# A change to a kernel

A Trainium2 kernel in raw Bass. Each change is traced through the code before it is run; then its result is given, and at the end why.

## The inputs

From the reference program:

~~~python
kernel_name = 'mk_adj_resnorm_d4_adj_r2_21c3e9'
~~~

The reference program's inputs, by name, type and shape:

~~~text
x: float32 [8192, 128]
adj: int32 [8192, 8192]
L0_gnn_a: float32 [256, 1]
L1_gnn_W_fc: float32 [128, 128]
L1_gnn_b_fc: float32 [128]
L1_gnn_w_att: float32 [256]
L1_gnn_b_att: float32 []
L2_gnn_W_w: float32 [128, 128]
L2_gnn_W_b: float32 [128]
L2_gnn_a: float32 [256, 1]
L3_gnn_W: float32 [128, 128]
L3_gnn_a: float32 [256, 1]
~~~

## The kernel

This version passes the check below. Parts that the changes do not touch are left out, as marked.

~~~python
from contextlib import ExitStack
import concourse.bass as bass
from concourse import mybir
P = 128
D = 128
TILES = 4
W = TILES * P
CHUNKS = 8
PB = 2 * CHUNKS
PCOLS = PB * P
RING = 8
QB = 4
QUADS = PB // QB
LAYERS = 4
AHEAD = 1
SLOPE = [0.01, None, 0.2, 0.2]
EPS = 1e-5
KAPPA = 8.0
CAP = 78.0
VC = D + 1
DL = D - 1
ALU = mybir.AluOpType
ACT = mybir.ActivationFunctionType
AX = mybir.AxisListType
# ... lines 25 to 27 left out
U8 = mybir.dt.uint8
U16 = mybir.dt.uint16
I32 = mybir.dt.int32
RMAX = bass.bass_isa.ReduceOp.max
class Chain:
    def __init__(self, engine, semaphore):
        self.engine, self.semaphore, self.at = engine, semaphore, 0
    def then(self, instruction):
        instruction.then_inc(self.semaphore, 1)
        self.at = self.at + 1
        self.engine.wait_ge(self.semaphore, self.at)
def gat4(nc, x, adj, a0, w1, b1, a1, w2, b2, a2, w3, a3, out):
    N = x.shape[0]
    NB = N // P
    S = NB // TILES
    PARTS = NB // PB
    NC = NB // 2
    TAIL = [6, 6, 6, 9]
    with ExitStack() as ctx:
        def sb(name, shape, dt, stack=ctx):
            return stack.enter_context(nc.sbuf_tensor(name, shape, dt))
        def sem(name):
            return ctx.enter_context(nc.semaphore(name))
        X = sb("X", [P, NB, D], F32)
        mask = sb("mask", [P, PARTS, TILES * PCOLS], U8)
        ident = sb("ident", [P, P], F32)
        ones = sb("ones", [P, P], F32)
        zeros = sb("zeros", [P, W], BF16)
        Wl = {1: sb("W1", [P, D], F32), 2: sb("W2", [P, D], F32), 3: sb("W3", [P, D], F32)}
        acol = {l: sb(f"acol{l}", [P, 2], F32) for l in (1, 2, 3)}
        arows = {l: sb(f"arows{l}", [P, 2, D], F32) for l in (1, 2, 3)}
        Wnat = {l: sb(f"Wnat{l}", [P, VC], F32) for l in (1, 2, 3)}
        bias_rows = {1: sb("bias1", [P, D], F32), 2: sb("bias2", [P, D], F32)}
        bcol = sb("bcol", [P, 1], F32)
        bdot = sb("bdot", [P, 2], F32)
        beta = sb("beta", [P, 1], F32)
        scores = sb("scores", [P, NB, 2], F32)
        tcol = sb("tcol", [P, NB], F32)
# ... lines 66 to 68 left out
        w_low = sb("w_low", [P, NB], F32)
        ones_r = sb("ones_r", [P, P], F32R)
        tpart = sb("tpart", [P, 1], F32)
        tmax = sb("tmax", [P, 1], F32)
        sbias = sb("sbias", [P, 1], F32)
        ccol = sb("ccol", [P, NB], F32)
        vcol = sb("vcol", [P, NB], F32)
        xsums = sb("xsums", [P, TILES, D], F32)
        xtot = sb("xtot", [P, 1], F32)
        xrows = sb("xrows", [P, P], F32)
        mean = sb("mean", [P, D], F32)
# ... lines 80 to 82 left out
        G = sb("G", [P, TILES, D], F32)
        Z = sb("Z", [P, TILES, D], F32)
# ... lines 85 to 91 left out
        Xnew = sb("Xnew", [P, TILES, D], F32)
        aggr = sb("aggr", [P, W], F32)
        with ExitStack() as stack:
# ... lines 95 to 98 left out
            avec = sb("avec", [P, 2, P], F32, stack)
            WT = sb("WT", [P, D], F32, stack)
            bcols = sb("bcols", [P, P], F32, stack)
            adj_in = sb("adj_in", [P, TILES, PCOLS], I32, stack)
            bytes_in = sb("bytes_in", [P, TILES, PCOLS], U8, stack)
# ... lines 104 to 114 left out
        ps = ctx.enter_context(nc.psum_tensor("ps", [P, 8, 512], F32))
        scratch = nc.dram_tensor("mask_scratch", (S, PARTS, P, TILES * PCOLS), U8, kind="Internal").ap()
        x_loaded = [sem(f"x_loaded{k}") for k in range(4)]
# ... lines 118 to 122 left out
        ident_zeroed = sem("ident_zeroed")
        ident_made = sem("ident_made")
        fills_made = sem("fills_made")
        w_turned = sem("w_turned")
        w_turn_kept = sem("w_turn_kept")
        avec_made = sem("avec_made")
        arows_summed = sem("arows_summed")
        arows_kept = sem("arows_kept")
        bias_scored = sem("bias_scored")
        wnat_made = sem("wnat_made")
        piece_positive = sem("piece_positive")
        piece_compared = sem("piece_compared")
        piece_signed = sem("piece_signed")
        piece_turned = sem("piece_turned")
        piece_kept = sem("piece_kept")
        pair_made = sem("pair_made")
# ... lines 139 to 153 left out
        x_new = sem("x_new")
        x_kept = sem("x_kept")
        scored = sem("scored")
        x_added = sem("x_added")
        tpart_made = sem("tpart_made")
        tmax_made = sem("tmax_made")
        exponents_made = sem("exponents_made")
        exps_made = sem("exps_made")
        xsums_zeroed = sem("xsums_zeroed")
        x_summed = sem("x_summed")
        xrows_made = sem("xrows_made")
        mean_summed = sem("mean_summed")
        mean_kept = sem("mean_kept")
# ... lines 167 to 170 left out
        y0_more = sem("y0_more")
# ... lines 172 to 179 left out
        w_spread = sem("w_spread")
        w_kept = sem("w_kept")
        vec_step = sem("vec_step")
        dve_waited = sem("dve_waited")
        act_waited = sem("act_waited")
        sp_waited = sem("sp_waited")
        x_v = x.rearrange("(c p b) d -> p c (b d)", p=P, b=QB)
# ... lines 187 to 192 left out
        def sums0(slot):
            return ps[:, bass.ds(2 * slot, 2), :].rearrange("p k (t e) -> p (k t) e", t=2)
        def sumsT(slot):
            return ps[:, bass.ds(slot, 1), :].rearrange("p k i -> p (k i)")
        NAT = ps[:, 2:4, :].rearrange("p k (t e) -> p (k t) e", t=2)
        X_SUM = ps[:, 3, 0:1]
        def mean_bank(l):
            return 4 if l else 0
        def mean_of(l):
            return ps[:, mean_bank(l), 0:D] if l else mean[:, :]
        HAS_S = (0, 2, 3)
# ... lines 204 to 212 left out
        def w_count(l, s):
            return s_before[l] + s
        def split_count(l, s, c):
            return ((l - 2) * S + s) * NC + c
# ... lines 217 to 220 left out
        def _(sp):
            def load_piece(s, m, t):
                g = s * PARTS + m
                if not (isinstance(g, int) and g == 0):
                    if t == TILES - 1:
                        sp.wait_ge(piece_signed, g)
                    else:
                        sp.wait_ge(piece_compared, (g - 1) * (TILES - 1) + t + 1)
                sp.dma_start(adj_in[:, t, :], adj_v[s, t, m]).then_inc(adj_loaded[t], 16)
            xq = NB // QB // 4
            for k in range(4):
# ... lines 232 to 235 left out
            def superblock0(s, last):
                for m in range(PARTS):
                    for t in range(TILES):
                        if m + 1 < PARTS:
                            load_piece(s, m + 1, t)
                        elif not last:
                            load_piece(s + 1, 0, t)
                    sp.wait_ge(piece_kept, TILES * (s * PARTS + m + 1))
                    sp.sem_inc(sp_waited, 1)
                    sp.dma_start(scratch[s, m].bitcast(I32), words[:, m, :]).then_inc(mask_saved[m], 16)
            with sp.Fori(0, S - 1) as s:
                superblock0(s, False)
            superblock0(S - 1, True)
            def load_part(l, s, m):
# ... lines 250 to 263 left out
        def _(pool):
# ... lines 265 to 270 left out
            def norm(l, s):
                pool.wait_ge(moments_made, 2 * (l * S + s + 1))
                nc.gpsimd.tensor_tensor(rstd[:, :], spread[:, :], power[:, :], ALU.pow).then_inc(rstd_made, 1)
                pool.wait_ge(rstd_made, l * S + s + 1)
                nc.gpsimd.tensor_tensor(shift[:, :], minus[:, :], rstd[:, :], ALU.mult).then_inc(norm_ready, 1)
            def low_w(n, columns):
                pool.wait_ge(w_high_made, n + 1)
                nc.gpsimd.tensor_tensor(w_low[:, columns], wcol[:, columns], w_high[:, columns].bitcast(F32),
                                        ALU.subtract).then_inc(w_low_made, 1)
            def add_x(l, s, rows):
                n = (l + 1) * S + s
                pool.wait_ge(x_added, n) if not (isinstance(n, int) and n == 0) else None
                nc.gpsimd.tensor_tensor(xsums[:, :, :], xsums[:, :, :], rows, ALU.add).then_inc(x_added, 1)
            def add_new(l, s):
                pool.wait_ge(x_new, l * S + s + 1)
                add_x(l, s, Xnew[:, :, :])
            def zero_sums(l):
                pool.wait_ge(x_summed, l + 1)
                nc.gpsimd.memset(xsums[:, :, :], 0.0).then_inc(xsums_zeroed, 1)
                pool.wait_ge(xsums_zeroed, l + 2)
            def low_weights(l, s, c):
                pool.wait_ge(high_made, split_count(l, s, c + 1))
                nc.gpsimd.tensor_tensor(split_lo[:, c % RING, :], split[:, c % RING, :],
                                        split_hi[:, c % RING, :].bitcast(F32), ALU.subtract).then_inc(low_made, 1)
# ... lines 295 to 310 left out
                        norm(l, s - 1)
                    if c == 3 * CHUNKS and not first and l < LAYERS - 1:
                        add_new(l, s - 1)
            nc.gpsimd.memset(xsums[:, :, :], 0.0).then_inc(xsums_zeroed, 1)
            pool.wait_ge(xsums_zeroed, 1)
            def add_input(q):
                pool.wait_ge(x_loaded[4 * q // S], 16)
                add_x(-1, q, X[:, TILES * q:TILES * (q + 1), :])
            for q in range(S // 2):
                add_input(q)
            for l in range(LAYERS):
                pool.wait_ge(tpart_made, l + 1)
                nc.gpsimd.partition_all_reduce(tmax[:, :], tpart[:, :], P, RMAX).then_inc(tmax_made, 1)
                if l == 0:
                    low_w(0, slice(0, TILES))
                elif l > 1:
                    low_w(S + l - 2, slice(0, NB))
                if l:
                    for q in range(S if l == 1 else AHEAD):
                        low_values(l, q)
                if l == 0:
                    for q in range(S // 2, S):
                        add_input(q)
                    for m in range(1, PARTS):
                        pool.wait_ge(exps_made, 1)
                        b = slice(PB * m, PB * (m + 1))
                        nc.gpsimd.tensor_tensor(
                            y[:, b, 0:D], X[:, b, :],
                            vcol[:, b].rearrange("p (q a) -> p q a", a=1).broadcast_to([P, PB, D]),
                            ALU.mult).then_inc(y0_more, 1)
                if l < LAYERS - 1:
                    zero_sums(l)
                if l == 0:
# ... lines 344 to 363 left out
        def _(act):
# ... lines 365 to 376 left out
                act.dma_start(bcol[:, :], b2.rearrange("(d a) -> d a", a=1)).then_inc(consts_loaded, 16)
            for l, w in ((1, w1), (2, w2), (3, w3)):
                act.dma_start(Wnat[l][:, 0:D], w[DL:D, :].broadcast_to([P, D])).then_inc(consts_loaded, 16)
            def sign_piece(s, m):
                g = s * PARTS + m
                t = TILES - 1
                act.wait_ge(adj_loaded[t], 16 * (g + 1))
                nc.scalar.activation(adj_in[:, t, :].bitcast(F32), adj_in[:, t, :], ACT.Relu)\
                    .then_inc(piece_positive, 1)
                if not (isinstance(g, int) and g == 0):
                    act.wait_ge(piece_turned, TILES * g)
                act.wait_ge(piece_positive, g + 1)
                nc.scalar.activation(bytes_in[:, t, :], adj_in[:, t, :].bitcast(F32), ACT.Sign)\
                    .then_inc(piece_signed, 1)
            def keep_piece(s, m, t):
                n = (s * PARTS + m) * TILES + t
                act.wait_ge(piece_turned, n + 1)
                if t == 0 and not (isinstance(s, int) and s == 0):
                    act.wait_ge(pair_made, ((s - 1) * PARTS + m + 1) * CHUNKS)
                    act.wait_ge(mask_saved[m], 16 * s)
                nc.scalar.activation(halves[:, m, t, :], ps[:, 4 + t, :].bitcast(U16), ACT.Copy)\
                    .then_inc(piece_kept, 1)
# ... lines 399 to 440 left out
            def between(l):
                if l:
                    act.wait_ge(x_kept, 16 * (l * S + 1))
                act.wait_ge(exponents_made, l + 1)
                if l != 1:
                    nc.scalar.activation(ccol[:, :], ccol[:, :], ACT.Exp)
                    if l:
                        nc.scalar.activation(wcol[:, :], wcol[:, :], ACT.Exp, scale=1.0 - SLOPE[l])\
                            .then_inc(w_made, 1)
                        act.wait_ge(w_made, S + l - 1)
                        nc.scalar.activation(w_high[:, :], wcol[:, :], ACT.Copy).then_inc(w_high_made, 1)
                nc.scalar.activation(vcol[:, :], vcol[:, :], ACT.Exp).then_inc(exps_made, 1)
                act.wait_ge(exps_made, l + 1)
                if l in HAS_S:
                    make_diag(l, 0)
                if l == 0:
                    nc.scalar.activation(y[:, :, D], vcol[:, :], ACT.Copy).then_inc(y0_made, 1)
                if l == 0:
                    keep_w(l, 0)
                if l == 0:
                    sign_piece(0, 0)
                    for t in range(TILES):
                        keep_piece(0, 0, t)
                if l == 0:
                    act.wait_ge(mean_summed, 1)
                    nc.scalar.activation(mean[:, :], ps[:, mean_bank(0), 0:D], ACT.Copy).then_inc(mean_kept, 1)
                    sign_piece(0, 1)
                    return
                for q in range(S if l == 1 else AHEAD):
                    high_values(l, q)
# ... lines 471 to 479 left out
            def normalise(l, s):
                act.wait_ge(norm_ready, l * S + s + 1)
                if l < LAYERS - 1:
                    act.wait_ge(scored, (l + 1) * S + s)
                    act.wait_ge(x_added, (l + 1) * S + s)
                act.wait_ge(x_kept, 16 * (l * S + s + 1))
                for t in range(TILES):
                    last = nc.scalar.activation(Xnew[:, t, :], Z[:, t, :], ACT.Identity,
# ... lines 488 to 492 left out
                else:
                    act.dma_start(out_v[s], Xnew[:, :, :].rearrange("p b d -> p (b d)"))\
                        .then_inc(x_kept, 16)
            def superblock0(s, first, last):
                for m in range(PARTS):
                    if m + 1 < PARTS or not last:
                        for t in range(TILES):
                            keep_piece(s if m + 1 < PARTS else s + 1, (m + 1) % PARTS, t)
                    if m + 2 < PARTS or not last:
                        sign_piece(s if m + 2 < PARTS else s + 1, (m + 2) % PARTS)
                    if m == 1 and not last:
                        make_diag(0, s + 1)
                    if m == 2 and not last:
                        keep_w(0, s + 1)
                    if m == 1 and not first:
                        normalise(0, s - 1)
# ... lines 509 to 551 left out
        def _(pe):
            pe.sem_inc(pair_free, RING)
            def turn_piece(s, m, t):
                g = s * PARTS + m
                if t == TILES - 1:
                    pe.wait_ge(piece_signed, g + 1)
                else:
                    pe.wait_ge(piece_compared, g * (TILES - 1) + t + 1)
                if not (isinstance(g, int) and g == 0):
                    pe.wait_ge(piece_kept, (g - 1) * TILES + t + 1)
                for c in range(QUADS):
                    last = pe.transpose(ps[:, 4 + t, c * P:(c + 1) * P],
                                        bytes32[:, t, c * P:(c + 1) * P], ident[:, :])
                last.then_inc(piece_turned, 1)
            pe.wait_ge(ident_made, 1)
            def make_constants():
                pe.wait_ge(consts_loaded, 16 * 12)
                for l in (1, 2, 3):
                    if l > 1:
                        pe.wait_ge(w_turn_kept, l - 1)
                    pe.transpose(ps[:, 2, 0:P], Wl[l][:, :], ident[:, :]).then_inc(w_turned, 1)
                    pe.wait_ge(w_turn_kept, l)
                    pe.wait_ge(avec_made, 2 * l)
                    if l > 1:
                        pe.wait_ge(arows_kept, l - 1)
                    for h in range(2):
                        pe.matmul(ps[:, 1, h * D:(h + 1) * D], avec[:, h, :], WT[:, :], start=True, stop=True)\
                            .then_inc(arows_summed, 1)
                pe.wait_ge(fills_made, 3)
                pe.matmul(ps[:, 0, 0:2], bcols[:, :], acol[2][:, :], start=True, stop=True).then_inc(bias_scored, 1)
                pe.wait_ge(arows_kept, 3)
            def spread_w(l, s):
                n = w_count(l, s)
                pe.wait_ge(diag_made, n + 1)
                if l == 0 and not (isinstance(n, int) and n == 0):
                    pe.wait_ge(w_kept, n)
                if isinstance(n, int) and n == 0:
                    pe.wait_ge(ones_cast, 1)
                for part in range(2):
                    last = pe.matmul(w_sums(l, s), ones_r[:, :],
                                     w_diag[:, part, :, :].rearrange("p t i -> p (t i)"),
                                     start=part == 0, stop=part == 1)
                last.then_inc(w_spread, 1)
            def between(l):
                if l == 0:
                    spread_w(0, 0)
                    for t in range(TILES - 1):
                        turn_piece(0, 0, t)
                    pe.wait_ge(w_kept, 1)
                    make_constants()
                    turn_piece(0, 0, TILES - 1)
                pe.wait_ge(x_added, (l + 1) * S)
                for t in range(TILES):
                    last = pe.matmul(X_SUM, xsums[:, t, :], ones[:, 0:1], start=t == 0, stop=t == TILES - 1)
                last.then_inc(x_summed, 1)
                pe.wait_ge(xrows_made, l + 1)
                if l == 1:
                    pe.wait_ge(piece_kept, TILES * PARTS * S)
                of_mean = pe.matmul(ps[:, mean_bank(l), 0:D], xrows[:, :], Wl[l][:, :] if l else ident[:, :],
                                    start=True, stop=l not in bias_rows)
                if l in bias_rows:
                    of_mean = pe.matmul(ps[:, mean_bank(l), 0:D], ident[:, :], bias_rows[l][:, :],
                                        start=False, stop=True)
                of_mean.then_inc(mean_summed, 1)
                if l > 1:
                    spread_w(l, 0)
                if l == 0:
                    pe.wait_ge(y0_made, 2)
                    pe.wait_ge(mean_kept, 1)
            def superblock0(s, slot, first, last):
                if not (isinstance(s, int) and s < 2):
                    pe.wait_ge(scored, S + s - 1)
                for k in range(2):
                    pe.matmul(sums0(slot)[:, 2 * k:2 * k + 2, 0:VC], zeros[:, 0:P], zeros[:, 0:2 * VC],
                              start=True, stop=False, skip_group_check=True)
                for m in range(PARTS):
                    end = m == PARTS - 1
                    if first and m:
                        pe.wait_ge(y0_more, m)
                    for c in range(CHUNKS):
                        pe.wait_ge(pair_made, s * NC + CHUNKS * m + c + 1)
                        for b in range(2):
                            for t in range(TILES):
                                mm = pe.matmul(sums0(slot)[:, t, 0:VC], pair[:, c % RING, b, t * P:(t + 1) * P],
                                               y[:, PB * m + 2 * c + b, :], start=False,
                                               stop=end and c == CHUNKS - 1 and b == 1, skip_group_check=True)
                        mm.then_inc(pair_free, 1)
                        if m == 3 and c == 0 and not last:
                            pe.wait_ge(w_kept, s + 2)
                        if c < TILES and (not end or not last):
                            turn_piece(s if not end else s + 1, (m + 1) % PARTS, c)
                        if m == 2 and c == CHUNKS - 1 and not last:
                            pe.wait_ge(piece_kept, TILES * (s * PARTS + 3) + 1)
                            spread_w(0, s + 1)
            def natural_sums(l, s):
                pe.wait_ge(aggr_kept, (l - 1) * S + s + 1)
                if not (isinstance(s, int) and s == 0 and l == 1):
                    pe.wait_ge(sums_read, l * S + s)
# ... lines 650 to 704 left out
        def _(dve):
            chain = Chain(dve, vec_step)
            nc.vector.memset(ones[:, :], 1.0).then_inc(fills_made, 1)
            nc.vector.memset(zeros[:, :], 0.0).then_inc(fills_made, 1)
            dve.wait_ge(fills_made, 1)
            nc.vector.tensor_copy(ones_r[:, :], ones[:, :]).then_inc(ones_cast, 1)
            def compare_piece(s, m, t):
                g = s * PARTS + m
                dve.wait_ge(adj_loaded[t], 16 * (g + 1))
                if not (isinstance(g, int) and g == 0):
                    dve.wait_ge(piece_turned, (g - 1) * TILES + t + 1)
                nc.vector.tensor_scalar(bytes_in[:, t, :], adj_in[:, t, :], 0.0, None, ALU.is_gt)\
                    .then_inc(piece_compared, 1)
            def score_rows(l, s, t, rows, which=None):
                if t == 0 and not (isinstance(s, int) and s == 0 and l == 0):
                    dve.wait_ge(scored, l * S + s)
# ... lines 721 to 739 left out
                                            tmax[:, 0:1], CAP / (1.0 - SLOPE[0]), ALU.add, ALU.min)\
                        .then_inc(w_asked, 1)
            def make_constants():
                dve.wait_ge(consts_loaded, 16 * 12)
                dve.wait_ge(fills_made, 2)
                nc.vector.tensor_scalar(bcols[:, :], ones[:, :], bcol[:, 0:1], None, ALU.mult).then_inc(fills_made, 1)
                nc.vector.memset(beta[:, :], 0.0).then_inc(fills_made, 1)
                for l in (1, 2, 3):
                    dve.wait_ge(w_turned, l)
                    if l > 1:
                        dve.wait_ge(arows_summed, 2 * (l - 1))
                    nc.vector.tensor_copy(WT[:, :], ps[:, 2, 0:P]).then_inc(w_turn_kept, 1)
                    for h in range(2):
                        nc.vector.tensor_scalar(avec[:, h, :], ones[:, :], acol[l][:, h:h + 1], None, ALU.mult)\
                            .then_inc(avec_made, 1)
                    dve.wait_ge(arows_summed, 2 * l)
                    nc.vector.tensor_copy(arows[l][:, :, :].rearrange("p h k -> p (h k)"), ps[:, 1, 0:2 * D])\
                        .then_inc(arows_kept, 1)
                dve.wait_ge(bias_scored, 1)
                dve.wait_ge(fills_made, 4)
                chain.then(nc.vector.tensor_copy(bdot[:, :], ps[:, 0, 0:2]))
                dve.wait_ge(ident_made, 1)
                for l in (1, 2, 3):
                    chain.then(nc.vector.tensor_tensor(Wnat[l][:, 0:D], Wl[l][:, :], Wnat[l][:, 0:D], ALU.subtract))
                    nc.vector.tensor_copy(Wnat[l][:, D:VC], ident[:, DL:D]).then_inc(wnat_made, 1)
                for l in bias_rows:
                    nc.vector.scalar_tensor_tensor(Wnat[l][:, 0:D], bias_rows[l][:, :], ident[:, DL:D],
                                                   Wnat[l][:, 0:D], ALU.mult, ALU.add).then_inc(wnat_made, 1)
                dve.wait_ge(wnat_made, 5)
                chain.then(nc.vector.tensor_tensor(beta[:, :], bdot[:, 0:1], bdot[:, 1:2], ALU.add))
            def between(l):
                dve.wait_ge(scored, (l + 1) * S)
                nc.vector.tensor_reduce(tpart[:, :], scores[:, :, 1], AX.X, ALU.max).then_inc(tpart_made, 1)
                dve.wait_ge(tmax_made, l + 1)
                chain.then(nc.vector.tensor_scalar(tcol[:, :], scores[:, :, 1], tmax[:, 0:1], None, ALU.subtract))
                if l != 1:
                    chain.then(nc.vector.tensor_scalar(ccol[:, :], tcol[:, :], -(1.0 - SLOPE[l]), CAP,
                                                       ALU.mult, ALU.min))
                    if l == 2:
                        chain.then(nc.vector.tensor_tensor(sbias[:, :], tmax[:, :], beta[:, :], ALU.add))
                    if l:
                        guard = sbias if l == 2 else tmax
                        chain.then(nc.vector.tensor_scalar(wcol[:, :], scores[:, :, 0], guard[:, 0:1],
                                                           CAP / (1.0 - SLOPE[l]), ALU.add, ALU.min))
                nc.vector.tensor_scalar(vcol[:, :], tcol[:, :], KAPPA, None, ALU.subtract)\
                    .then_inc(exponents_made, 1)
                if l == 0:
                    for t in range(TILES):
                        score_s(0, t)
                    dve.wait_ge(exps_made, 1)
                    nc.vector.tensor_tensor(y[:, 0:PB, 0:D], X[:, 0:PB, :],
                                            vcol[:, 0:PB].rearrange("p (q a) -> p q a", a=1).broadcast_to([P, PB, D]),
                                            ALU.mult).then_inc(y0_made, 1)
                    for t in range(TILES - 1):
                        compare_piece(0, 0, t)
                    make_constants()
                dve.wait_ge(x_summed, l + 1)
                chain.then(nc.vector.tensor_copy(xtot[:, :], X_SUM))
                if l:
                    dve.wait_ge(mean_summed, l)
                nc.vector.tensor_scalar(xrows[:, :], ones[:, :], xtot[:, 0:1], 1.0 / N, ALU.mult, ALU.mult)\
                    .then_inc(xrows_made, 1)
                dve.wait_ge(exps_made, l + 1)
                if l > 1:
                    v = vcol[:, :].rearrange("p (c b) -> p c b", b=2)
                    nc.vector.tensor_copy(y_full[:, :, DL], v[:, :, 0])
                    nc.vector.tensor_tensor(y_full[:, :, 0:DL],
                                            X[:, :, :].rearrange("p (c b) d -> p c b d", b=2)[:, :, 0, 0:DL],
                                            v[:, :, 0:1].broadcast_to([P, NC, DL]), ALU.mult)\
                        .then_inc(y_full_made, 1)
# ... lines 810 to 884 left out
            def superblock(l, s, slot, first, last, base):
                for m in range(PARTS):
# ... lines 887 to 891 left out
                    if behind:
                        stages = tail(l, s - 1, 1 - slot, base + (s - 1) * TAIL[l])
                    dve.wait_ge(*loaded)
                    for c in range(CHUNKS):
                        if l == 0 and c < TILES - 1 and (m + 1 < PARTS or not last):
                            compare_piece(s if m + 1 < PARTS else s + 1, (m + 1) % PARTS, c)
                        step(l, s, slot, m, c, c % RING)
                        if l == 0 and m == 0 and c < TILES and not last:
                            score_s(s + 1, c)
                        if behind:
                            next(stages, None)
# ... lines 903 to 921 left out
_INS = ["x", "adj", "L0_gnn_a", "L1_gnn_W_fc", "L1_gnn_b_fc", "L1_gnn_w_att", "L2_gnn_W_w", "L2_gnn_W_b",
        "L2_gnn_a", "L3_gnn_W", "L3_gnn_a"]
def kernel(**inputs):
# ... lines 925 to 930 left out
    for name in _INS:
# ... lines 932 to 935 left out
        args.append(nc.dram_tensor(f"in_{name}_dram", a.shape, _mybir.dt.from_np(a.dtype), kind="ExternalInput").ap())
    n, d = inputs["x"].shape
    args.append(nc.dram_tensor("out_0_dram", (n, d), _mybir.dt.float32, kind="ExternalOutput").ap())
# ... lines 939 to 942 left out
~~~

## The check

Each version is built for the chip and then run in the instruction-level simulator with its race detector on. The run must end, and the outputs must be finite and agree with the reference within bounds. A version can fail by a data race, a semaphore race, a deadlock, NaN or inf, wrong values, a read of memory that it has not written, or a refusal by the build. The simulator fills memory that was never written with NaN and refuses most reads of bytes that still belong to an earlier tile.

## Change 1, to the kernel above

~~~diff
--- before.py
+++ after.py
@@ -13,6 +13,9 @@
 QUADS = PB // QB
 LAYERS = 4
 AHEAD = 1
+COMPARED = 2
+SQUASHED = TILES - COMPARED
+STEEP = 100.0
 SLOPE = [0.01, None, 0.2, 0.2]
 EPS = 1e-5
 KAPPA = 8.0
@@ -28,7 +31,6 @@
 U8 = mybir.dt.uint8
 U16 = mybir.dt.uint16
 I32 = mybir.dt.int32
-RMAX = bass.bass_isa.ReduceOp.max
 class Chain:
     def __init__(self, engine, semaphore):
         self.engine, self.semaphore, self.at = engine, semaphore, 0
@@ -59,6 +61,7 @@
         Wnat = {l: sb(f"Wnat{l}", [P, VC], F32) for l in (1, 2, 3)}
         bias_rows = {1: sb("bias1", [P, D], F32), 2: sb("bias2", [P, D], F32)}
         bcol = sb("bcol", [P, 1], F32)
+        half = sb("half", [P, 1], F32)
         bdot = sb("bdot", [P, 2], F32)
         beta = sb("beta", [P, 1], F32)
         scores = sb("scores", [P, NB, 2], F32)
@@ -69,6 +72,7 @@
         w_low = sb("w_low", [P, NB], F32)
         ones_r = sb("ones_r", [P, P], F32R)
         tpart = sb("tpart", [P, 1], F32)
+        tdiag = sb("tdiag", [P, P], F32)
         tmax = sb("tmax", [P, 1], F32)
         sbias = sb("sbias", [P, 1], F32)
         ccol = sb("ccol", [P, NB], F32)
@@ -123,6 +127,7 @@
         ident_zeroed = sem("ident_zeroed")
         ident_made = sem("ident_made")
         fills_made = sem("fills_made")
+        half_made = sem("half_made")
         w_turned = sem("w_turned")
         w_turn_kept = sem("w_turn_kept")
         avec_made = sem("avec_made")
@@ -130,9 +135,9 @@
         arows_kept = sem("arows_kept")
         bias_scored = sem("bias_scored")
         wnat_made = sem("wnat_made")
-        piece_positive = sem("piece_positive")
         piece_compared = sem("piece_compared")
-        piece_signed = sem("piece_signed")
+        piece_first = sem("piece_first")
+        piece_squashed = sem("piece_squashed")
         piece_turned = sem("piece_turned")
         piece_kept = sem("piece_kept")
         pair_made = sem("pair_made")
@@ -155,8 +160,8 @@
         x_kept = sem("x_kept")
         scored = sem("scored")
         x_added = sem("x_added")
-        tpart_made = sem("tpart_made")
-        tmax_made = sem("tmax_made")
+        tdiag_made = sem("tdiag_made")
+        tparts_spread = sem("tparts_spread")
         exponents_made = sem("exponents_made")
         exps_made = sem("exps_made")
         xsums_zeroed = sem("xsums_zeroed")
@@ -180,6 +185,8 @@
         w_spread = sem("w_spread")
         w_kept = sem("w_kept")
         vec_step = sem("vec_step")
+        const_step = sem("const_step")
+        bias_kept = sem("bias_kept")
         dve_waited = sem("dve_waited")
         act_waited = sem("act_waited")
         sp_waited = sem("sp_waited")
@@ -196,8 +203,11 @@
             return ps[:, bass.ds(slot, 1), :].rearrange("p k i -> p (k i)")
         NAT = ps[:, 2:4, :].rearrange("p k (t e) -> p (k t) e", t=2)
         X_SUM = ps[:, 3, 0:1]
+        T_SPREAD = ps[:, 5, 2 * P:3 * P]
         def mean_bank(l):
-            return 4 if l else 0
+            return 4 if l else 3
+        def mean_sums(l):
+            return ps[:, mean_bank(l), 0:D] if l else ps[:, mean_bank(0), P:P + D]
         def mean_of(l):
             return ps[:, mean_bank(l), 0:D] if l else mean[:, :]
         HAS_S = (0, 2, 3)
@@ -222,10 +232,13 @@
             def load_piece(s, m, t):
                 g = s * PARTS + m
                 if not (isinstance(g, int) and g == 0):
-                    if t == TILES - 1:
-                        sp.wait_ge(piece_signed, g)
+                    if t >= COMPARED:
+                        if isinstance(g, int) and g == 1:
+                            sp.wait_ge(piece_first, t - COMPARED + 1)
+                        else:
+                            sp.wait_ge(piece_squashed, (g - 2) * SQUASHED + t - COMPARED + 1)
                     else:
-                        sp.wait_ge(piece_compared, (g - 1) * (TILES - 1) + t + 1)
+                        sp.wait_ge(piece_compared, (g - 1) * COMPARED + t + 1)
                 sp.dma_start(adj_in[:, t, :], adj_v[s, t, m]).then_inc(adj_loaded[t], 16)
             xq = NB // QB // 4
             for k in range(4):
@@ -243,7 +256,8 @@
                     sp.wait_ge(piece_kept, TILES * (s * PARTS + m + 1))
                     sp.sem_inc(sp_waited, 1)
                     sp.dma_start(scratch[s, m].bitcast(I32), words[:, m, :]).then_inc(mask_saved[m], 16)
-            with sp.Fori(0, S - 1) as s:
+            superblock0(0, False)
+            with sp.Fori(1, S - 1) as s:
                 superblock0(s, False)
             superblock0(S - 1, True)
             def load_part(l, s, m):
@@ -277,17 +291,16 @@
                 pool.wait_ge(w_high_made, n + 1)
                 nc.gpsimd.tensor_tensor(w_low[:, columns], wcol[:, columns], w_high[:, columns].bitcast(F32),
                                         ALU.subtract).then_inc(w_low_made, 1)
-            def add_x(l, s, rows):
-                n = (l + 1) * S + s
-                pool.wait_ge(x_added, n) if not (isinstance(n, int) and n == 0) else None
-                nc.gpsimd.tensor_tensor(xsums[:, :, :], xsums[:, :, :], rows, ALU.add).then_inc(x_added, 1)
             def add_new(l, s):
-                pool.wait_ge(x_new, l * S + s + 1)
-                add_x(l, s, Xnew[:, :, :])
+                n = l * S + s
+                pool.wait_ge(x_new, n + 1)
+                if not (isinstance(n, int) and n == 0):
+                    pool.wait_ge(x_added, n)
+                nc.gpsimd.tensor_tensor(xsums[:, :, :], xsums[:, :, :], Xnew[:, :, :], ALU.add).then_inc(x_added, 1)
             def zero_sums(l):
                 pool.wait_ge(x_summed, l + 1)
                 nc.gpsimd.memset(xsums[:, :, :], 0.0).then_inc(xsums_zeroed, 1)
-                pool.wait_ge(xsums_zeroed, l + 2)
+                pool.wait_ge(xsums_zeroed, l + 1)
             def low_weights(l, s, c):
                 pool.wait_ge(high_made, split_count(l, s, c + 1))
                 nc.gpsimd.tensor_tensor(split_lo[:, c % RING, :], split[:, c % RING, :],
@@ -311,16 +324,7 @@
                         norm(l, s - 1)
                     if c == 3 * CHUNKS and not first and l < LAYERS - 1:
                         add_new(l, s - 1)
-            nc.gpsimd.memset(xsums[:, :, :], 0.0).then_inc(xsums_zeroed, 1)
-            pool.wait_ge(xsums_zeroed, 1)
-            def add_input(q):
-                pool.wait_ge(x_loaded[4 * q // S], 16)
-                add_x(-1, q, X[:, TILES * q:TILES * (q + 1), :])
-            for q in range(S // 2):
-                add_input(q)
             for l in range(LAYERS):
-                pool.wait_ge(tpart_made, l + 1)
-                nc.gpsimd.partition_all_reduce(tmax[:, :], tpart[:, :], P, RMAX).then_inc(tmax_made, 1)
                 if l == 0:
                     low_w(0, slice(0, TILES))
                 elif l > 1:
@@ -328,16 +332,6 @@
                 if l:
                     for q in range(S if l == 1 else AHEAD):
                         low_values(l, q)
-                if l == 0:
-                    for q in range(S // 2, S):
-                        add_input(q)
-                    for m in range(1, PARTS):
-                        pool.wait_ge(exps_made, 1)
-                        b = slice(PB * m, PB * (m + 1))
-                        nc.gpsimd.tensor_tensor(
-                            y[:, b, 0:D], X[:, b, :],
-                            vcol[:, b].rearrange("p (q a) -> p q a", a=1).broadcast_to([P, PB, D]),
-                            ALU.mult).then_inc(y0_more, 1)
                 if l < LAYERS - 1:
                     zero_sums(l)
                 if l == 0:
@@ -377,17 +371,13 @@
                 act.dma_start(bcol[:, :], b2.rearrange("(d a) -> d a", a=1)).then_inc(consts_loaded, 16)
             for l, w in ((1, w1), (2, w2), (3, w3)):
                 act.dma_start(Wnat[l][:, 0:D], w[DL:D, :].broadcast_to([P, D])).then_inc(consts_loaded, 16)
-            def sign_piece(s, m):
+            def squash_piece(s, m, t):
                 g = s * PARTS + m
-                t = TILES - 1
                 act.wait_ge(adj_loaded[t], 16 * (g + 1))
-                nc.scalar.activation(adj_in[:, t, :].bitcast(F32), adj_in[:, t, :], ACT.Relu)\
-                    .then_inc(piece_positive, 1)
                 if not (isinstance(g, int) and g == 0):
-                    act.wait_ge(piece_turned, TILES * g)
-                act.wait_ge(piece_positive, g + 1)
-                nc.scalar.activation(bytes_in[:, t, :], adj_in[:, t, :].bitcast(F32), ACT.Sign)\
-                    .then_inc(piece_signed, 1)
+                    act.wait_ge(piece_turned, TILES * (g - 1) + t + 1)
+                nc.scalar.activation(bytes_in[:, t, :], adj_in[:, t, :], ACT.Sigmoid, bias=half[:, :], scale=STEEP)\
+                    .then_inc(piece_squashed, 1)
             def keep_piece(s, m, t):
                 n = (s * PARTS + m) * TILES + t
                 act.wait_ge(piece_turned, n + 1)
@@ -458,13 +448,14 @@
                 if l == 0:
                     keep_w(l, 0)
                 if l == 0:
-                    sign_piece(0, 0)
+                    act.wait_ge(half_made, 1)
                     for t in range(TILES):
                         keep_piece(0, 0, t)
                 if l == 0:
                     act.wait_ge(mean_summed, 1)
-                    nc.scalar.activation(mean[:, :], ps[:, mean_bank(0), 0:D], ACT.Copy).then_inc(mean_kept, 1)
-                    sign_piece(0, 1)
+                    nc.scalar.activation(mean[:, :], mean_sums(0), ACT.Copy).then_inc(mean_kept, 1)
+                    for t in range(COMPARED, TILES):
+                        squash_piece(0, 1, t)
                     return
                 for q in range(S if l == 1 else AHEAD):
                     high_values(l, q)
@@ -481,7 +472,8 @@
                 act.wait_ge(norm_ready, l * S + s + 1)
                 if l < LAYERS - 1:
                     act.wait_ge(scored, (l + 1) * S + s)
-                    act.wait_ge(x_added, (l + 1) * S + s)
+                    if not (isinstance(s, int) and l * S + s == 0):
+                        act.wait_ge(x_added, l * S + s)
                 act.wait_ge(x_kept, 16 * (l * S + s + 1))
                 for t in range(TILES):
                     last = nc.scalar.activation(Xnew[:, t, :], Z[:, t, :], ACT.Identity,
@@ -493,13 +485,20 @@
                 else:
                     act.dma_start(out_v[s], Xnew[:, :, :].rearrange("p b d -> p (b d)"))\
                         .then_inc(x_kept, 16)
+            def values0(m):
+                for k in range(PB * m, PB * (m + 1)):
+                    done = nc.scalar.activation(y[:, k, 0:D], X[:, k, :], ACT.Identity, scale=vcol[:, k:k + 1])
+                done.then_inc(y0_more, 1)
             def superblock0(s, first, last):
                 for m in range(PARTS):
+                    if first and m + 1 < PARTS:
+                        values0(m + 1)
                     if m + 1 < PARTS or not last:
                         for t in range(TILES):
                             keep_piece(s if m + 1 < PARTS else s + 1, (m + 1) % PARTS, t)
                     if m + 2 < PARTS or not last:
-                        sign_piece(s if m + 2 < PARTS else s + 1, (m + 2) % PARTS)
+                        for t in range(COMPARED, TILES):
+                            squash_piece(s if m + 2 < PARTS else s + 1, (m + 2) % PARTS, t)
                     if m == 1 and not last:
                         make_diag(0, s + 1)
                     if m == 2 and not last:
@@ -553,10 +552,12 @@
             pe.sem_inc(pair_free, RING)
             def turn_piece(s, m, t):
                 g = s * PARTS + m
-                if t == TILES - 1:
-                    pe.wait_ge(piece_signed, g + 1)
+                if t >= COMPARED and isinstance(g, int) and g == 0:
+                    pe.wait_ge(piece_first, t - COMPARED + 1)
+                elif t >= COMPARED:
+                    pe.wait_ge(piece_squashed, (g - 1) * SQUASHED + t - COMPARED + 1)
                 else:
-                    pe.wait_ge(piece_compared, g * (TILES - 1) + t + 1)
+                    pe.wait_ge(piece_compared, g * COMPARED + t + 1)
                 if not (isinstance(g, int) and g == 0):
                     pe.wait_ge(piece_kept, (g - 1) * TILES + t + 1)
                 for c in range(QUADS):
@@ -567,19 +568,24 @@
             def make_constants():
                 pe.wait_ge(consts_loaded, 16 * 12)
                 for l in (1, 2, 3):
-                    if l > 1:
-                        pe.wait_ge(w_turn_kept, l - 1)
                     pe.transpose(ps[:, 2, 0:P], Wl[l][:, :], ident[:, :]).then_inc(w_turned, 1)
+                    yield
                     pe.wait_ge(w_turn_kept, l)
                     pe.wait_ge(avec_made, 2 * l)
                     if l > 1:
                         pe.wait_ge(arows_kept, l - 1)
                     for h in range(2):
-                        pe.matmul(ps[:, 1, h * D:(h + 1) * D], avec[:, h, :], WT[:, :], start=True, stop=True)\
-                            .then_inc(arows_summed, 1)
+                        pe.matmul(ps[:, 2, P + h * D:P + (h + 1) * D], avec[:, h, :], WT[:, :],
+                                  start=True, stop=True).then_inc(arows_summed, 1)
                 pe.wait_ge(fills_made, 3)
-                pe.matmul(ps[:, 0, 0:2], bcols[:, :], acol[2][:, :], start=True, stop=True).then_inc(bias_scored, 1)
-                pe.wait_ge(arows_kept, 3)
+                pe.matmul(ps[:, 2, 3 * P:3 * P + 2], bcols[:, :], acol[2][:, :], start=True, stop=True)\
+                    .then_inc(bias_scored, 1)
+            def sum_input(k):
+                pe.wait_ge(x_loaded[k], 16)
+                for b in range(PB * k, PB * (k + 1)):
+                    last = pe.matmul(X_SUM, X[:, b, :], ones[:, 0:1], start=b == 0, stop=b == NB - 1)
+                if k == PARTS - 1:
+                    last.then_inc(x_summed, 1)
             def spread_w(l, s):
                 n = w_count(l, s)
                 pe.wait_ge(diag_made, n + 1)
@@ -592,38 +598,47 @@
                                      w_diag[:, part, :, :].rearrange("p t i -> p (t i)"),
                                      start=part == 0, stop=part == 1)
                 last.then_inc(w_spread, 1)
+            def spread_tparts(l):
+                pe.wait_ge(tdiag_made, l + 1)
+                pe.matmul(T_SPREAD, ones[:, :], tdiag[:, :], start=True, stop=True).then_inc(tparts_spread, 1)
             def between(l):
                 if l == 0:
+                    pe.wait_ge(fills_made, 2)
+                    sum_input(0)
+                    sum_input(1)
+                    spread_tparts(0)
+                    sum_input(2)
                     spread_w(0, 0)
-                    for t in range(TILES - 1):
+                    sum_input(3)
+                    for t in range(TILES):
                         turn_piece(0, 0, t)
-                    pe.wait_ge(w_kept, 1)
-                    make_constants()
-                    turn_piece(0, 0, TILES - 1)
-                pe.wait_ge(x_added, (l + 1) * S)
-                for t in range(TILES):
-                    last = pe.matmul(X_SUM, xsums[:, t, :], ones[:, 0:1], start=t == 0, stop=t == TILES - 1)
-                last.then_inc(x_summed, 1)
+                else:
+                    if l == 1:
+                        pe.wait_ge(piece_kept, TILES * PARTS * S)
+                    spread_tparts(l)
+                    pe.wait_ge(x_added, l * S)
+                    for t in range(TILES):
+                        last = pe.matmul(X_SUM, xsums[:, t, :], ones[:, 0:1], start=t == 0, stop=t == TILES - 1)
+                    last.then_inc(x_summed, 1)
                 pe.wait_ge(xrows_made, l + 1)
-                if l == 1:
-                    pe.wait_ge(piece_kept, TILES * PARTS * S)
-                of_mean = pe.matmul(ps[:, mean_bank(l), 0:D], xrows[:, :], Wl[l][:, :] if l else ident[:, :],
+                of_mean = pe.matmul(mean_sums(l), xrows[:, :], Wl[l][:, :] if l else ident[:, :],
                                     start=True, stop=l not in bias_rows)
                 if l in bias_rows:
-                    of_mean = pe.matmul(ps[:, mean_bank(l), 0:D], ident[:, :], bias_rows[l][:, :],
+                    of_mean = pe.matmul(mean_sums(l), ident[:, :], bias_rows[l][:, :],
                                         start=False, stop=True)
                 of_mean.then_inc(mean_summed, 1)
                 if l > 1:
                     spread_w(l, 0)
                 if l == 0:
                     pe.wait_ge(y0_made, 2)
-                    pe.wait_ge(mean_kept, 1)
+                    pe.wait_ge(w_kept, 1)
             def superblock0(s, slot, first, last):
                 if not (isinstance(s, int) and s < 2):
                     pe.wait_ge(scored, S + s - 1)
                 for k in range(2):
                     pe.matmul(sums0(slot)[:, 2 * k:2 * k + 2, 0:VC], zeros[:, 0:P], zeros[:, 0:2 * VC],
                               start=True, stop=False, skip_group_check=True)
+                constants = make_constants() if first else None
                 for m in range(PARTS):
                     end = m == PARTS - 1
                     if first and m:
@@ -636,6 +651,8 @@
                                                y[:, PB * m + 2 * c + b, :], start=False,
                                                stop=end and c == CHUNKS - 1 and b == 1, skip_group_check=True)
                         mm.then_inc(pair_free, 1)
+                        if first and CHUNKS * m + c in (4, 10, 16, 22):
+                            next(constants, None)
                         if m == 3 and c == 0 and not last:
                             pe.wait_ge(w_kept, s + 2)
                         if c < TILES and (not end or not last):
@@ -643,6 +660,10 @@
                         if m == 2 and c == CHUNKS - 1 and not last:
                             pe.wait_ge(piece_kept, TILES * (s * PARTS + 3) + 1)
                             spread_w(0, s + 1)
+                if first:
+                    pe.wait_ge(mean_kept, 1)
+                    pe.wait_ge(arows_kept, 3)
+                    pe.wait_ge(bias_kept, 1)
             def natural_sums(l, s):
                 pe.wait_ge(aggr_kept, (l - 1) * S + s + 1)
                 if not (isinstance(s, int) and s == 0 and l == 1):
@@ -706,6 +727,7 @@
             chain = Chain(dve, vec_step)
             nc.vector.memset(ones[:, :], 1.0).then_inc(fills_made, 1)
             nc.vector.memset(zeros[:, :], 0.0).then_inc(fills_made, 1)
+            nc.vector.memset(half[:, :], -0.5 * STEEP).then_inc(half_made, 1)
             dve.wait_ge(fills_made, 1)
             nc.vector.tensor_copy(ones_r[:, :], ones[:, :]).then_inc(ones_cast, 1)
             def compare_piece(s, m, t):
@@ -714,7 +736,7 @@
                 if not (isinstance(g, int) and g == 0):
                     dve.wait_ge(piece_turned, (g - 1) * TILES + t + 1)
                 nc.vector.tensor_scalar(bytes_in[:, t, :], adj_in[:, t, :], 0.0, None, ALU.is_gt)\
-                    .then_inc(piece_compared, 1)
+                    .then_inc(piece_compared if t < COMPARED else piece_first, 1)
             def score_rows(l, s, t, rows, which=None):
                 if t == 0 and not (isinstance(s, int) and s == 0 and l == 0):
                     dve.wait_ge(scored, l * S + s)
@@ -740,10 +762,15 @@
                                             tmax[:, 0:1], CAP / (1.0 - SLOPE[0]), ALU.add, ALU.min)\
                         .then_inc(w_asked, 1)
             def make_constants():
+                step = Chain(dve, const_step)
                 dve.wait_ge(consts_loaded, 16 * 12)
-                dve.wait_ge(fills_made, 2)
                 nc.vector.tensor_scalar(bcols[:, :], ones[:, :], bcol[:, 0:1], None, ALU.mult).then_inc(fills_made, 1)
-                nc.vector.memset(beta[:, :], 0.0).then_inc(fills_made, 1)
+                for l in (1, 2, 3):
+                    step.then(nc.vector.tensor_tensor(Wnat[l][:, 0:D], Wl[l][:, :], Wnat[l][:, 0:D], ALU.subtract))
+                    nc.vector.tensor_copy(Wnat[l][:, D:VC], ident[:, DL:D]).then_inc(wnat_made, 1)
+                for l in bias_rows:
+                    nc.vector.scalar_tensor_tensor(Wnat[l][:, 0:D], bias_rows[l][:, :], ident[:, DL:D],
+                                                   Wnat[l][:, 0:D], ALU.mult, ALU.add).then_inc(wnat_made, 1)
                 for l in (1, 2, 3):
                     dve.wait_ge(w_turned, l)
                     if l > 1:
@@ -752,25 +779,23 @@
                     for h in range(2):
                         nc.vector.tensor_scalar(avec[:, h, :], ones[:, :], acol[l][:, h:h + 1], None, ALU.mult)\
                             .then_inc(avec_made, 1)
+                    yield
                     dve.wait_ge(arows_summed, 2 * l)
-                    nc.vector.tensor_copy(arows[l][:, :, :].rearrange("p h k -> p (h k)"), ps[:, 1, 0:2 * D])\
+                    nc.vector.tensor_copy(arows[l][:, :, :].rearrange("p h k -> p (h k)"), ps[:, 2, P:3 * P])\
                         .then_inc(arows_kept, 1)
                 dve.wait_ge(bias_scored, 1)
-                dve.wait_ge(fills_made, 4)
-                chain.then(nc.vector.tensor_copy(bdot[:, :], ps[:, 0, 0:2]))
-                dve.wait_ge(ident_made, 1)
-                for l in (1, 2, 3):
-                    chain.then(nc.vector.tensor_tensor(Wnat[l][:, 0:D], Wl[l][:, :], Wnat[l][:, 0:D], ALU.subtract))
-                    nc.vector.tensor_copy(Wnat[l][:, D:VC], ident[:, DL:D]).then_inc(wnat_made, 1)
-                for l in bias_rows:
-                    nc.vector.scalar_tensor_tensor(Wnat[l][:, 0:D], bias_rows[l][:, :], ident[:, DL:D],
-                                                   Wnat[l][:, 0:D], ALU.mult, ALU.add).then_inc(wnat_made, 1)
+                nc.vector.tensor_copy(bdot[:, :], ps[:, 2, 3 * P:3 * P + 2]).then_inc(bias_kept, 1)
+                dve.wait_ge(bias_kept, 1)
                 dve.wait_ge(wnat_made, 5)
-                chain.then(nc.vector.tensor_tensor(beta[:, :], bdot[:, 0:1], bdot[:, 1:2], ALU.add))
+                step.then(nc.vector.tensor_tensor(beta[:, :], bdot[:, 0:1], bdot[:, 1:2], ALU.add))
             def between(l):
                 dve.wait_ge(scored, (l + 1) * S)
-                nc.vector.tensor_reduce(tpart[:, :], scores[:, :, 1], AX.X, ALU.max).then_inc(tpart_made, 1)
-                dve.wait_ge(tmax_made, l + 1)
+                chain.then(nc.vector.tensor_reduce(tpart[:, :], scores[:, :, 1], AX.X, ALU.max))
+                dve.wait_ge(ident_made, 1)
+                nc.vector.tensor_scalar(tdiag[:, :], ident[:, :], tpart[:, 0:1], None, ALU.mult)\
+                    .then_inc(tdiag_made, 1)
+                dve.wait_ge(tparts_spread, l + 1)
+                chain.then(nc.vector.tensor_reduce(tmax[:, :], T_SPREAD, AX.X, ALU.max))
                 chain.then(nc.vector.tensor_scalar(tcol[:, :], scores[:, :, 1], tmax[:, 0:1], None, ALU.subtract))
                 if l != 1:
                     chain.then(nc.vector.tensor_scalar(ccol[:, :], tcol[:, :], -(1.0 - SLOPE[l]), CAP,
@@ -790,9 +815,8 @@
                     nc.vector.tensor_tensor(y[:, 0:PB, 0:D], X[:, 0:PB, :],
                                             vcol[:, 0:PB].rearrange("p (q a) -> p q a", a=1).broadcast_to([P, PB, D]),
                                             ALU.mult).then_inc(y0_made, 1)
-                    for t in range(TILES - 1):
+                    for t in range(TILES):
                         compare_piece(0, 0, t)
-                    make_constants()
                 dve.wait_ge(x_summed, l + 1)
                 chain.then(nc.vector.tensor_copy(xtot[:, :], X_SUM))
                 if l:
@@ -892,10 +916,14 @@
                     if behind:
                         stages = tail(l, s - 1, 1 - slot, base + (s - 1) * TAIL[l])
                     dve.wait_ge(*loaded)
+                    if l == 0 and first and m == 0:
+                        constants = make_constants()
                     for c in range(CHUNKS):
-                        if l == 0 and c < TILES - 1 and (m + 1 < PARTS or not last):
+                        if l == 0 and c < COMPARED and (m + 1 < PARTS or not last):
                             compare_piece(s if m + 1 < PARTS else s + 1, (m + 1) % PARTS, c)
                         step(l, s, slot, m, c, c % RING)
+                        if l == 0 and first and CHUNKS * m + c in (8, 14, 20, 26):
+                            next(constants, None)
                         if l == 0 and m == 0 and c < TILES and not last:
                             score_s(s + 1, c)
                         if behind:
~~~

### Trace

1. Hunks in order.
- Constants: `COMPARED = 2`, `SQUASHED = 2`, `STEEP`; `RMAX` goes.
- SBUF: `half`, `tdiag`. Semaphores: `half_made`, `piece_first`, `piece_squashed`, `tdiag_made`, `tparts_spread`, `const_step`, `bias_kept`.
- PSUM: `T_SPREAD` in bank 5, columns 256:384; the layer 0 mean moves to bank 3, columns 128:256.
- SP: load waits are recounted; superblock 0 is peeled.
- Pool: the first memset, `add_input`, the all-reduce and the `y0_more` products go.
- ACT: Sigmoid replaces Relu and Sign, and now runs on t = 2, 3; `values0` makes `y` from block 16 on.
- PE: `sum_input`, `spread_tparts`; `make_constants` becomes a generator in bank 2.
- DVE: tile maxima through `tdiag`; four first compares; `make_constants` becomes a generator.

2. Numbers. `PB` is 16. `values0` and the four `x_loaded` semaphores fit PARTS = 4, so NB = 64, S = 16, NC = 32.

3. Are the piece counts right? Piece 0 is compared by DVE for t = 0..3, and `piece_compared if t < COMPARED else piece_first` gives 2 and 2. Piece 1, t = 2: SP waits `piece_first` 1, PE waits `piece_squashed` (1-1)*2+1 = 1. Piece 2, t = 3: SP waits (2-2)*2+2 = 2, the second squash of piece 1. Piece 4, t = 2: SP waits 5, the first squash of piece 3. The g == 1 case needs an integer, and `superblock0(0, False)` supplies it. Piece g, t < 2 waits `(g - 1) * COMPARED + t + 1`, in issue order. The last superblock loads no next piece at m = 3. The counts agree.

4. Are `bytes_in` and `adj_in` reused safely? The squash waits `piece_turned` at `TILES * (g - 1) + t + 1`, which is the turn of the same t in piece g-1, and PE turns in t order. SP reloads after the squash has completed. One activation now reads `adj_in` and writes `bytes_in`, so the former Relu dependency is gone along with its semaphore.

5. Does the Sigmoid give the same bytes? `bias=half` is -50 and the scale is 100. An entry 0 gives about 2e-22, stored as 0; 1 gives sigmoid(50), which is 1 in fp32; a negative entry gives 0. Per the Trainium skill's ScalarE page, the bias may be a `[128,1]` operand. `half` is set by DVE before `half_made`, awaited before the first squash. The values hold.

6. Maxima. `ones.T @ tdiag` puts `tpart[j]` in column j of every row, and the DVE reduce over 128 columns gives `tmax`. `chain.then` covers `tpart` and `tmax`; `tdiag_made` and `tparts_spread` reach l+1 per layer. Does `turn_piece(0, 0, 1)` overwrite bank 5 early? It waits `piece_compared` 2, issued by DVE after the chained `tmax` reduce. At l = 1, PE awaits all `piece_kept` before writing bank 5. For later layers, `tdiag_made` follows `scored`, (l+1)*S; whether left-out lines use bank 5 too is not shown.

7. Input sum. `sum_input` runs 64 matmuls into bank 3 column 0, starting at b = 0, with `x_loaded[k]` awaited. Between them lie `T_SPREAD` in bank 5 and `spread_w(0, 0)`. By the PSUM page a start clears only its own bank, so the group survives unless `w_sums(0, 0)` is bank 3; that helper is left out. The mean in bank 3 starts only after `xrows_made`, which follows the chained read of `X_SUM`.

8. Pool removals. `xsums` is first written by `zero_sums(0)` after `x_summed` 1, with `xsums_zeroed` 1 awaited. `add_new(0, 0)` has n = 0 and needs no predecessor; n = 5 waits 5. PE at l = 1 wants `x_added` 16, and layer 0 yields 16. `normalise` waits n, so the previous add has read `Xnew`. The offset S is gone from every printed wait.

9. `values0`. The first trip writes blocks 16..31 and gives `y0_more` 1; the last gives 3 for blocks 48..63. PE waits 1, 2, 3. ACT reads `vcol` after `exps_made`, and `X` after `exponents_made`, which follows `scored`. Can ACT stall PE in a cycle? ACT m = 1 begins after piece 1 is turned, in PE m = 0; then `y0_more` 2 is made before PE m = 2 needs it. No cycle.

10. Generators. PE advances at 4, 10, 16, 22 and DVE at 8, 14, 20, 26.
- PE 4: transpose 1. DVE 8: needs `w_turned` 1, makes `WT`, `avec`.
- PE 10: needs `w_turn_kept` 1, sums rows 1, then transpose 2. DVE 14: needs `arows_summed` 2 and `w_turned` 2.
- PE 16: needs `arows_kept` 1 from DVE 14. DVE 20: needs `arows_summed` 4, `w_turned` 3.
- PE 22: needs `arows_kept` 2 and `fills_made` 3. DVE 26: needs 6 and `bias_scored`.
DVE may be 8 pairs ahead; at 26 it needs pair 18 freed, while PE 22 needs pairs already made. Four `next` calls finish each generator. `fills_made` totals 3, and `beta` is written whole before layer 2 reads it. No deadlock.

11. Bank 2 during those steps. Transposes write columns 0:128, rows 128:384, bias 384:386. DVE copies `ps[:, 2, P:3 * P]` after `arows_summed` 2, while PE issues transpose 2 into columns 0:128 straight after those matmuls. Is that pair ordered? Nothing makes transpose 2 wait for `arows_kept` 1. The same holds for the bias matmul beside rows 3. The bytes are disjoint, so data are not lost by address, but the PSUM page says one bank and quadrant touched by two engines at once is an error on silicon. Distance: PE issues transpose 2 at pair 10; DVE reads only after step 14. PE would have to lag about four pairs for them to meet. With PE close behind DVE, the write has ended long before. This remains a real exposure on an unfavourable schedule; it bites if the detector orders by bank rather than bytes or time.

12. Before superblock 1 writes banks 2 and 3, PE awaits `mean_kept` 1, `arows_kept` 3 and `bias_kept` 1. DVE's read of `mean` in superblock 0's tail follows pairs that needed `y0_more`, issued on ACT after the mean copy; by the PSUM page ACT's queue is strict FIFO. `w_kept` 1 is now awaited after the turns and mean; whether `w_sums(0, 0)` lies outside banks 3 to 7 is in the omitted lines. The old turns of banks 4 to 6 also preceded that wait, and the new wait stands ahead of the banks 0 and 1 writes.

13. Weighing: counts, first writes and waits close. The riskiest access is DVE's row copy from bank 2 beside the next transpose. Its bytes are closed by the disjoint columns `P:3 * P` and `0:P`, its time only by the four-pair spacing. A pass is the likelier forecast, with a bank conflict as the main alternative.

Verdict before the run: it passes the check (chance of passing: 62 in 100).

### Result

The version failed with a data race.

~~~text
PsumBankConflict: PSUM bank conflict (core 0): DVE READ(ps) and the earlier PE WRITE(ps) both use PSUM bank 2, partitions 0-31, and nothing orders them: the earlier instruction is PE instruction #202 and engine DVE is only synchronized with PE instructions through #201.
Prior Instruction I-3227 :  PE Matmult out=[dt.float32@ps_set+1024:[[4096, 128], [1, 128]]] in=[dt.float32@ident_set:[[128, 128], [1, 128]], dt.float32@W2_set:[[128, 128], [1, 128]]] start_tensor_calc=True stop_tensor_calc=True is_transpose=True tile_size=(128, 128) tile_position=(0, 0)  update:S[w_turned]++1
Current Instruction I-7489 : DVE TensorCopy wait:S[arows_summed]>=2 out=[dt.float32@arows1_set:[[256, 128], [1, 256]]] in=[dt.float32@ps_set+1152:[[4096, 128], [1, 256]]]  update:S[arows_kept]++1
~~~

## Trying a fix

Step 11 found it: PE #202 is transpose 2, the `W2` write of bank 2 that follows the rows 1 matmuls. DVE's `arows1` copy waits only `arows_summed` 2, hence is ordered through #201. Transpose 3 and the bias matmul repeat the slip beside rows 2 and rows 3.

~~~diff
--- before.py
+++ after.py
@@ -782,7 +782,10 @@
                     yield
                     dve.wait_ge(arows_summed, 2 * l)
+                    if l < 3:
+                        dve.wait_ge(w_turned, l + 1)
+                    else:
+                        dve.wait_ge(bias_scored, 1)
                     nc.vector.tensor_copy(arows[l][:, :, :].rearrange("p h k -> p (h k)"), ps[:, 2, P:3 * P])\
                         .then_inc(arows_kept, 1)
-                dve.wait_ge(bias_scored, 1)
                 nc.vector.tensor_copy(bdot[:, :], ps[:, 2, 3 * P:3 * P + 2]).then_inc(bias_kept, 1)
                 dve.wait_ge(bias_kept, 1)
~~~

Each row copy now follows the last PE write of bank 2 issued before PE's next `arows_kept` wait, or its closing waits for the bias. Transposes 2 and 3 and the bias matmul stand in the same PE steps (10, 16, 22) as the rows already awaited, and DVE needed them at steps 14, 20 and 26 anyway, so no new cycle arises. The main risk is a second conflict that this one hid, likely over bank 5, should left-out lines use it. Chance of passing: 79 in 100.

The patched version passed the check.

The run confirms that the three row copies are now ordered after the bank 2 write that PE issues behind each pair of row matmuls, and no second conflict showed; the patched version was not run on a chip. It cures the fault and keeps the change's packing of bank 2. It gives up only the overlap of a row copy with that write. The feared conflict over bank 5 rested on left-out lines. The two waits were not tested apart, and no other printed place needs the same mend.

## Why change 1 failed

The rule is the PSUM page's in the Trainium skill: two engines must be kept apart by bank and quadrant, so disjoint columns do not help. A wait on `arows_summed` covers the row matmuls and nothing that PE issues behind them. Before the change the rows stood in bank 1, the transposes in bank 2 and the bias product in bank 0. On a chip, overlap would raise `PSUM_COLLISION` and can return wrong data.

The trace in hindsight. Step 11 found the pair and even noted that "Nothing makes transpose 2 wait for `arows_kept` 1", but discounted it on "Distance: PE issues transpose 2 at pair 10; DVE reads only after step 14". Spacing in program order is not a wait: DVE step 14 needs only pair 6 freed, so PE may still be short of pair 10, and DVE then wakes on `arows_summed` 2 just as the transpose starts.

The check carries a race detector, and step 11 itself cited the bank rule. So step 13's disjoint columns settled nothing for the bank, and its "four-pair spacing" gave no order in time; its claim that the waits close was false for the three row copies. The transpose of W3 beside the second row copy and the bias matmul beside the third were further instances; step 11 named only the second of these. In the patched version the copies wait for `w_turned` or `bias_scored` as well.

To carry over. When a change packs formerly separate PSUM outputs into one bank, list each access to that bank from another engine and find the waits that order it against every PE write that shares a quadrant of the bank with it, including the write issued right after the increment it waits for; disjoint columns and loop spacing are not order.
